# A change to a kernel

A Trainium2 kernel in raw Bass. Each change is traced through the code before it is run; then its result is given, and at the end why.

## The inputs

From the reference program:

~~~python
kernel_name = 'mk_xattn_ffn_d1_seqx_r4_30f332'
~~~

The reference program's inputs, by name, type and shape:

~~~text
x: float32 [8, 100, 256]
ctx_1024: float32 [8, 361, 256]
L0_xattn_Wq: float32 [256, 256]
L0_xattn_bq: float32 [256]
L0_xattn_Wk: float32 [256, 256]
L0_xattn_bk: float32 [256]
L0_xattn_Wv: float32 [256, 256]
L0_xattn_bv: float32 [256]
L0_xattn_Wo: float32 [256, 256]
L0_xattn_bo: float32 [256]
L0_ffn_router_w: float32 [256, 8]
L0_ffn_expert_bias: float32 [8]
L0_ffn_w1: float32 [8, 256, 256]
L0_ffn_w2: float32 [8, 256, 256]
L0_ffn_w3: float32 [8, 256, 256]
L0_ffn_sw1: float32 [256, 256]
L0_ffn_sw2: float32 [256, 256]
L0_ffn_sw3: float32 [256, 256]
~~~

## The kernel

This version passes the check below. Parts that the changes do not touch are left out, as marked.

~~~python
from contextlib import ExitStack
from typing import Any, NamedTuple
import numpy as np
import concourse.bass as bass
from concourse import mybir
F32 = mybir.dt.float32
F32R = mybir.dt.float32r
BF16 = mybir.dt.bfloat16
I32 = mybir.dt.int32
U32 = mybir.dt.uint32
ACT = mybir.ActivationFunctionType
ALU = mybir.AluOpType
AX_X = mybir.AxisListType.X
P = 128
BANK = 512
EPS = 1e-5
PARTS = 3
RUNS = [(0, 3, 0), (1, 3, 48), (2, 1, 99)]
PASSES = [(0, 0), (1, 0), (0, 1)]
FIRST = 16512
class Step(NamedTuple):
    pair: Any
    odd: int
    @property
    def n(self):
        return 2 * self.pair + self.odd
    def plus(self, k):
        return Step(self.pair + (self.odd + k) // 2, (self.odd + k) % 2)
def at(n):
    return Step(n // 2, n % 2)
def row(ap, n):
    return ap[bass.ds(n, 1)].rearrange("a r c -> (a r) c")
def row_of(ap, n):
    return ap[bass.ds(n, 1)].rearrange("a c -> (a c)")
def wait_count(eng, sem, count):
    if isinstance(count, int) and count <= 0:
        return
    eng.wait_ge(sem, count)
def xattn_ffn(nc, x, ctx_in, wq, bq, wk, bk, wv, bv, wo, bo, router_w, expert_bias,
              w1, w2, w3, sw1, sw2, sw3, out):
    B, SQ, D = x.shape
    SK = ctx_in.shape[1]
    H = 16
    HD = D // H
    E, _, F = w1.shape
    KC = D // P
    FC = F // P
    TC = (SK + P - 1) // P
    SKP = TC * P
    LAST = SK - (TC - 1) * P
    SKE = SK + SK % 2
    HG = 4
    G = H // HG
    GQ = HG * SQ
    COPIES = sum(k for _, k, _ in RUNS)
    ROWS = COPIES * HD + PARTS
    ONES = 96
    NT = B * SQ
    HALF = NT // 2
    HB = B // 2
    HM = H // KC
    SCALE = HD ** -0.5
    S_BANKS = TC
    TOPK = 2
    BLOCKS = (TOPK * NT + E * (P - 1)) // P
    VK = 8
    VB = E * VK
    UP = KC * 2 * F
    EW = 2 * UP + KC * 2 * D
    IDTOP = 4095
    FAR = 64
    XG, XB, YB = 8, 3, 4
    with ExitStack() as ctx:
        def place(offset, name, shape, dt=F32):
            return nc.alloc_sbuf_tensor_at(name, shape, dt, offset=offset)
        SIZE = {F32: 4, F32R: 4, I32: 4, U32: 4, BF16: 2}
        top = [FIRST]
        def take(size):
            top[0] += (size + 31) // 32 * 32
            return top[0] - (size + 31) // 32 * 32
        def sb(name, shape, dt=F32):
            size = SIZE[dt]
            for n in shape[1:]:
                size *= n
            return place(take(size), name, shape, dt)
        def sem(name):
            return ctx.enter_context(nc.semaphore(name))
        ONE = 4 * EW
# ... lines 89 to 106 left out
        select = place(middle + 2 * H * HALF, "select", [P, PARTS, HM, ROWS + 1], BF16)
        kp_ahead = place(middle + 2 * H * HALF + 2 * PARTS * HM * (ROWS + 1), "kp_ahead", [P, KC, PARTS, SKE], BF16)
        cx = [place(middle + 2 * ONE + i * 4 * TC * D, f"cx{i}", [P, TC, D]) for i in range(2)]
        kf = place(middle + 2 * ONE + 8 * TC * D, "kf", [P, KC, SKE])
# ... lines 111 to 131 left out
        kr = place(kr_at, "kr", [P, KC, SKE])
        kp = place(kr_at + 2912, "kp", [P, KC, PARTS, SKE], BF16)
        place_onehot = place(kr_at, "place_onehot", [SQ, B * TOPK, P], BF16)
        logitsT = place(kr_at + 4096, "logitsT", [E, NT])
# ... lines 136 to 185 left out
        slot_run = sb("slot_run", [SQ, B, TOPK], I32)
        slot_block = sb("slot_block", [SQ, B, TOPK])
        ids_i = sb("ids_i", [SQ, B, TOPK], I32)
        id_bits = sb("id_bits", [SQ, B, TOPK, 2], I32)
        id_part = sb("id_part", [SQ, B, TOPK, 2])
        count_i = sb("count_i", [P, P], I32)
        count_f = sb("count_f", [P, P])
        earlier = sb("earlier", [SQ, SQ], BF16)
        ones = sb("ones", [SQ, P], BF16)
        start_i = sb("start_i", [P, E, VK], I32)
        starts = sb("starts", [P, E, VK])
        before_v = sb("before_v", [P, VB])
        used = sb("used", [P, VB])
        used_before = sb("used_before", [P, VB])
        block_at = sb("block_at", [P, 1])
        block_id = sb("block_id", [P, BLOCKS])
        id_scale = sb("id_scale", [P, 1])
        part_i = sb("part_i", [P, 1], I32)
        run_i = sb("run_i", [P, 1], I32)
        run_of = sb("run_of", [P, 1])
        same_v = sb("same_v", [P, VB])
        expert_i = sb("expert_i", [P, 1], I32)
        expert_of = sb("expert_of", [P, 1])
        table = sb("table", [P, BLOCKS])
        idsT = sb("idsT", [P, P])
        row_out = sb("row_out", [P, BLOCKS], I32)
        row_in = sb("row_in", [P, BLOCKS], I32)
        block_expert = sb("block_expert", [1, BLOCKS], I32)
        table_seen = sb("table_seen", [1, 2])
        q_dram = nc.dram_tensor("q_parts", [PARTS, D, NT], BF16, kind="Internal").ap()
        xn_dram = nc.dram_tensor("xn_rows", [NT, D], F32, kind="Internal").ap()
        y_dram = nc.dram_tensor("expert_rows", [NT * TOPK, D], F32, kind="Internal").ap()
        k_dram = [nc.dram_tensor(f"k_parts{i}", [KC, PARTS, HD, HM, SKE], BF16, kind="Internal").ap() for i in range(3)]
        bank = [ctx.enter_context(nc.psum_tensor(f"bank{i}", [P, BANK], F32)) for i in range(8)]
        s_bank = bank[0:3]
        o_bank = bank[3]
        m_bank = bank[4:6]
        MID = range(5, 13)
        max_banks = [4 + h % 2 for h in range(MID.start)]
        max_banks += [(5, 7, 4)[(h - MID.start) % 3] for h in MID]
        max_banks += [4 + (h - MID.stop) % 2 for h in range(MID.stop, H)]
        first_max_banks = [2 + h % 2 for h in range(H)]
        second_max_banks = [4 + h % 2 for h in range(H)]
        first_mt_bank, *mt_bank = [b[ONES:ONES + PARTS, 0:HM * SQ // 2].bitcast(BF16) for b in (bank[1], bank[7], bank[0])]
        g_bank = bank[6:8]
        x2_bank = [(bank[4][:, 0:HALF], bank[5][:, 0:HALF]),
                   (bank[4][:, 0:2 * SQ], bank[4][:, 2 * SQ:4 * SQ]),
                   (bank[4][:, 0:SQ], bank[4][:, SQ:2 * SQ]),
                   (bank[6][:, 0:SQ], bank[6][:, SQ:2 * SQ])]
        logits_bank = [bank[6][0:E, 0:HALF], bank[5][0:E, 0:2 * SQ], bank[7][0:E, 0:2 * SQ]]
        lg_bank = bank[7][0:SQ, 256:256 + HB * E]
        rank_bank = bank[7][0:SQ, 320:320 + HB * E]
        count_bank = bank[3][:, 0:E]
        ids_bank = bank[6][:, 0:P]
        rows_bank = bank[7][:, 448:448 + BLOCKS]
        expert_bank = bank[7][0:1, 480:480 + BLOCKS]
        u_bank = bank[0:2]
        y_bank = bank[2:4]
        ht_bank = bank[4:6]
        xt_bank = bank[6:8]
        s_ones = sem("ident_base")
        s_ident = sem("ident_ready")
        s_const = sem("consts_ready")
        s_kones = sem("k_stack_ones")
        s_bk_mm = sem("k_bias_reordered")
        s_bk = sem("k_bias_ready")
        s_reorder = sem("reordering_ready")
        s_noshift = sem("shift_rows_zeroed")
        s_qcut = sem("query_cut_chain")
        s_step = sem("shift_chain")
        s_nrm = sem("norm_chain")
        s_apart = sem("wait_apart")
        s_iota = sem("iota_ready")
        d_x = [sem(f"x_in{i}") for i in range(3)]
        d_wkv = [sem("wk_in"), sem("wv_in")]
        d_wq = sem("wq_in")
        d_bias = sem("bias_in")
        d_late = sem("late_consts_in")
        s_wkv_hi = sem("wkv_hi_ready")
        s_wkv_lo = sem("wkv_lo_ready")
        s_vec = sem("vector_chain")
        s_gp = sem("pool_chain")
        s_var = sem("var_ready")
        s_rstd = sem("rstd_ready")
        s_xn = sem("xn_ready")
        s_xt_mm = sem("xn_transposed")
        s_xt = sem("xnT_ready")
        s_q_mm = sem("q_projected")
        s_qf = sem("qf_ready")
        s_qp = sem("q_parts_ready")
        d_q = [sem(f"q_parts_stored{i}") for i in range(2)]
        s_noshift_first = sem("first_shift_rows_zeroed")
        s_sel_zero = sem("select_zeroed")
        s_select = sem("select_ready")
        s_sel_mm = sem("first_stack_selected")
        s_sel_ev = sem("first_stack_evacuated")
        d_qst = [sem(f"q_stack_in{i}") for i in range(2)]
        d_cx = [sem(f"ctx_in{i}") for i in range(2)]
        s_ct_mm = sem("ctx_transposed")
        s_ct_hi = sem("ctxT_hi_ready")
        s_ct_lo = sem("ctxT_lo_ready")
        s_k_mm = sem("k_projected")
        s_k_ev = sem("k_evacuated")
        s_v_mm = sem("v_projected")
        s_v_ev = sem("v_evacuated")
        s_kp = sem("k_parts_ready")
        d_k = [sem(f"k_parts_stored_m{m}") for m in range(KC)]
        d_kst = [[sem(f"k_stack{i}_in_m{m}") for m in range(KC)] for i in range(2)]
        s_bv = sem("bv_spread")
        s_bias_mm = sem("bv_times_wo_done")
        s_bias = sem("output_bias_ready")
        s_m_mm = sem("max_scores_done")
        s_m_rd = sem("max_reduced")
        s_mp = sem("shift_parts_ready")
        s_mt_mm = sem("shift_transposed")
        s_mt_ev = sem("shift_evacuated")
        s_s_mm = sem("scores_done")
        s_exp = sem("exp_done")
        s_pv = sem("pv_done")
        s_sums = sem("sums_evacuated")
        s_sums_mm = sem("sums_transposed")
        s_norm = sem("heads_normalised")
        s_ht_mm = sem("heads_transposed")
        s_ht = sem("headsT_ready")
        s_o_mm = sem("attn_out_done")
        s_o_ev = sem("attn_out_added")
        s_xn2 = sem("xn2_ready")
        s_x2_mm = sem("xn2_transposed")
        s_x2_hi = sem("xn2T_hi_ready")
        s_x2_lo = sem("xn2T_lo_ready")
        s_rw_hi = sem("router_w_hi_ready")
        s_rw_lo = sem("router_w_lo_ready")
        s_lt_mm = sem("logitsT_done")
        s_lt = sem("logitsT_ready")
        s_lg_mm = sem("logits_done")
        s_lg = sem("logits_shifted")
        s_ex = sem("router_exp_done")
        s_chosen = sem("experts_chosen")
        s_csum = sem("chosen_summed")
        s_rank_mm = sem("ranks_done")
        s_count_mm = sem("counts_done")
        s_onehot = sem("onehots_ready")
        s_ids_mm = sem("ids_done")
        s_ids = sem("ids_evacuated")
        s_table = sem("table_ready")
        s_rows_mm = sem("rows_done")
        s_rows = sem("rows_ready")
        s_expert = sem("block_experts_ready")
        s_rconst = sem("router_consts_ready")
        d_xn = sem("xn_rows_stored")
        d_w = [sem(f"w_in{i}") for i in range(E + 1)]
        s_w_hi = sem("w_hi_ready")
        s_w_hi_act = sem("w_hi_ready_by_act")
        s_w = sem("w_ready")
        d_g = [sem(f"rows_in{i}") for i in range(XG)]
        s_tx = sem("rows_transposed")
        s_xhi = sem("rowsT_hi_ready")
        s_xlo = sem("rowsT_lo_ready")
        s_up = sem("up_done")
        s_sil = sem("silu_done")
        s_h = sem("hidden_ready")
        s_th = sem("hidden_transposed")
        s_hhi = sem("hT_hi_ready")
        s_hlo = sem("hT_lo_ready")
        s_dn = sem("down_done")
        s_yc = sem("down_lo_evacuated")
        s_y = sem("y_ready")
        d_s = [sem(f"rows_out{i}") for i in range(YB)]
        d_yb = [sem(f"expert_rows_in{b}") for b in range(B)]
        s_first = sem("first_expert_added")
        s_acc = sem("y_added")
        d_out = sem("out_stored")
        LATE = 5
        def chunk_order(g):
            return [1, 2, 0] if g % G == 0 else [0, 1, 2]
        QUERIES = [range(1), range(1, HB), range(HB, B)]
        LN2 = [range(0, 2), range(2, HB), range(HB, B - 2), range(B - 2, B - 1), range(B - 1, B)]
        X2 = [range(HB), range(HB, B - 2), range(B - 2, B - 1), range(B - 1, B)]
        ROUTE = [range(HB), range(HB, B)]
        FRONT = 4
        units = [(0, b) for b in range(FRONT)] + [(1, r) for r in range(BLOCKS)] + [(0, b) for b in range(FRONT, B)]
        UNITS = len(units)
        LN2_HI_OF = [1, 1, 1, 1, 2, 2, 3, 4]
        EXP0 = S_BANKS
        PV0 = 2
        O0 = 2
        xnT_banks = (0, 2, 6)
        q_banks = (2, 0, 6)
        block = ctx.enter_context(nc.Block())
        def half_batches(half):
            return range(half * HB, half * HB + HB)
        def query_cols(g):
            return slice(QUERIES[g][0] * SQ, (QUERIES[g][-1] + 1) * SQ)
        def tokens(part, c, first, last):
            half = first // HALF
            return xT_part[half][part][:, c, first - half * HALF:last - half * HALF]
        def queries(b, first, last, heads):
            cols = slice(b.n % HB * SQ, (b.n % HB + 1) * SQ)
            return qst[b.n // HB][first:last, heads, cols]
        def kp_of(b):
            return kp_ahead if b.n == 1 else kp
        def kp_free(b):
            return 16 * (b.n - (b.n in (1, 2)))
        def shift_bank(b, m):
            return first_mt_bank if b.n == 0 and m == 0 else mt_bank[m]
        def wkv_columns(t, i, by):
            t = t[:, i, :, :].rearrange("p c n -> p (c n)")
            if i:
                return t
            order = "p (m h d) -> p m d h" if by == "h" else "p (m d h) -> p m d h"
            return t.rearrange(order, h=HM, d=HD)
        def weight_parts(e):
            w, raw = (ws, ws_raw) if e == E else (wb, wb_raw)
            i = 0 if e == E else e
            down = [t[:, i, 2 * UP:EW].rearrange("p (c k n) -> p c k n", c=FC, k=2) for t in (w, raw)]
            return ((w[:, i, 0:UP], w[:, i, UP:2 * UP], raw[:, i, UP:2 * UP]),
                    (down[0][:, :, 0, :], down[0][:, :, 1, :], down[1][:, :, 1, :]))
        @block.sync
        def _(sp):
            def load_ctx(b):
                wait_count(sp, s_ct_mm, KC * (b.n - 1))
                sp.dma_start(cx[b.odd][:, 0:TC - 1, :], row(ctx_in, b.n)[0:(TC - 1) * P, :].rearrange(
                    "(c p) d -> p c d", p=P)).then_inc(d_cx[b.odd], 16)
                sp.dma_start(cx[b.odd][0:LAST, TC - 1, :], row(ctx_in, b.n)[(TC - 1) * P:SK, :]).then_inc(d_cx[b.odd], 16)
            def store_k(b, m):
                sp.wait_ge(s_kp, KC * b.n + m + 1)
                sp.dma_start(k_dram[b.n % 3][m].rearrange("k d h t -> (d h) k t"), kp_of(b)[:, m, :, :]).then_inc(d_k[m], 16)
            def stack_k(b, m):
                sp.wait_ge(d_k[m], 16 * (b.n + 1))
                sp.sem_inc(s_apart, 1)
                if b.n >= 2:
                    sp.wait_ge(s_s_mm, TC * (G * (b.n - 2) + G // KC * (m + 1)))
                    sp.sem_inc(s_apart, 1)
                for _, parts, first in RUNS:
                    sp.dma_start(kst[b.odd][first:first + parts * HD, m * HM:(m + 1) * HM, :],
                                 k_dram[b.n % 3][m][0:parts].rearrange("k d h t -> (k d) h t")
                                 ).then_inc(d_kst[b.odd][m], 16)
            def store_q(half, m):
                cols = query_cols(half + 1)
                sp.wait_ge(s_qp, KC * (half + 1) + m + 1)
                sp.dma_start(q_dram[:, m * P:(m + 1) * P, cols].rearrange("q p t -> p q t"),
                             qp[:, :, m, cols]).then_inc(d_q[half], 16)
            def stack_q_parts(half):
                built = 0 if half else SQ
                cols = slice(half * HALF + built, (half + 1) * HALF)
                sp.wait_ge(d_q[half], 16 * KC)
                for part, copies, first in RUNS:
                    for k in range(copies):
                        sp.dma_start(qst[half][first + k * HD:first + (k + 1) * HD, :, built:HALF],
                                     q_dram[part, :, cols].rearrange("(h d) t -> d h t", d=HD)).then_inc(d_qst[half], 16)
            def load_weights(e):
                if e < 3:
                    sp.wait_ge(s_wkv_lo, 2)
                    sp.wait_ge(s_bias, 1)
                    sp.wait_ge(d_q[1], 16 * KC)
                elif e < 5:
                    sp.wait_ge(s_s_mm, TC * G * HB)
                elif e == 5:
                    sp.wait_ge(s_ct_mm, KC * B)
                    sp.wait_ge(s_kp, KC * B)
                elif e < E:
                    sp.wait_ge(s_s_mm, TC * G * (B - E + e + 1))
                raw, i = (ws_raw, 0) if e == E else (wb_raw, e)
                up_raw = raw[:, i, UP:2 * UP].rearrange("p (c w n) -> p c w n", c=KC, w=2)
                down_raw = raw[:, i, 2 * UP:EW].rearrange("p (c k n) -> p c k n", c=FC, k=2)
                first, second, third = (sw1, sw3, sw2) if e == E else (w1[e], w3[e], w2[e])
                for dst, w in ((up_raw[:, :, 0, :], first), (up_raw[:, :, 1, :], second), (down_raw[:, :, 1, :], third)):
                    sp.dma_start(dst, w.rearrange("(c p) n -> p c n", p=P)).then_inc(d_w[e], 16)
            def load_x(g):
                batches = slice(QUERIES[g][0], QUERIES[g][-1] + 1)
                for first, last in ((0, 96), (96, SQ)):
                    sp.dma_start(x_all[first:last, batches, :], x[batches, first:last, :].rearrange("b q d -> q b d")
                                 ).then_inc(d_x[g], 16)
            def store_rows(batches):
                first, last = batches[0], batches[-1] + 1
                sp.wait_ge(s_xn2, last)
                sp.dma_start(xn_dram[first * SQ:last * SQ, :].rearrange("(b q) d -> q b d", q=SQ),
                             xn[:, first:last, :]).then_inc(d_xn, 16)
            sp.dma_start(x_all[:, 0, :], x[0]).then_inc(d_x[0], 16)
            sp.dma_start(wkv_sb[:, 0, :, :], wk.rearrange("(c p) n -> p c n", p=P)).then_inc(d_wkv[0], 16)
            sp.wait_ge(s_const, 2)
            load_ctx(at(0))
            sp.dma_start(wq_sb[:, :, :], wq.rearrange("(c p) n -> p c n", p=P)).then_inc(d_wq, 16)
            sp.dma_start(bq_col[:, :], bq.rearrange("(c p) -> p c", p=P), allow_slow_non_contiguous=True).then_inc(d_bias, 16)
            sp.dma_start(bk_col[:, :], bk.rearrange("(c p) -> p c", p=P), allow_slow_non_contiguous=True).then_inc(d_bias, 16)
            load_ctx(at(1))
            load_x(1)
            sp.dma_start(wkv_sb[:, 1, :, :], wv.rearrange("(c p) n -> p c n", p=P)).then_inc(d_wkv[1], 16)
            load_ctx(at(2))
            load_x(2)
            sp.dma_start(wo_sb[:, :, :], wo.rearrange("(c p) n -> p c n", p=P)).then_inc(d_late, 16)
            sp.dma_start(bv_col[:, :], bv.rearrange("(c p) -> p c", p=P), allow_slow_non_contiguous=True).then_inc(d_late, 16)
            sp.dma_start(bo_rows[:, :], bo.partition_broadcast(SQ)).then_inc(d_late, 16)
            sp.dma_start(rw_sb[:, :, :], router_w.rearrange("(c p) e -> p c e", p=P)).then_inc(d_late, 16)
            sp.dma_start(eb_row[:, :], expert_bias.partition_broadcast(SQ)).then_inc(d_late, 16)
            load_ctx(at(3))
            sp.wait_ge(s_kones, 2)
            store_k(at(0), 0)
            stack_k(at(0), 0)
            store_k(at(0), 1)
            stack_k(at(0), 1)
            store_k(at(1), 0)
            store_q(0, 0)
            store_q(0, 1)
            store_k(at(1), 1)
            stack_q_parts(0)
            stack_k(at(1), 0)
            stack_k(at(1), 1)
            store_k(at(2), 0)
            store_k(at(2), 1)
            def iteration(i, weights):
                if i.n + 4 < B:
                    load_ctx(i.plus(4))
                if i.n == 1:
                    for m in range(KC):
                        store_q(1, m)
                stack_k(i.plus(2), 0)
                if i.n == 0:
                    stack_k(i.plus(2), 1)
                if i.n + 3 < B:
                    for m in range(KC):
                        store_k(i.plus(3), m)
                if i.n:
                    stack_k(i.plus(2), 1)
                if weights is not None:
                    load_weights(weights)
                if i.n == 1:
                    stack_q_parts(1)
            for n, e in enumerate((E, None, 0, 1, 2, 3)):
                iteration(at(n), e)
            load_weights(4)
            load_weights(5)
            store_rows(LN2[0])
            store_rows(LN2[1])
            load_weights(6)
            store_rows(LN2[2])
            store_rows(LN2[3])
            load_weights(7)
            store_rows(LN2[4])
            for i in range(YB):
                sp.wait_ge(d_s[i], 16 * (BLOCKS // YB))
            for b in range(B):
                sp.dma_start(yb[:, b, :, :], y_dram[b * SQ * TOPK:(b + 1) * SQ * TOPK, :].rearrange(
                    "(q k) d -> q k d", k=TOPK)).then_inc(d_yb[b], 16)
            for b in range(B):
                sp.wait_ge(s_acc, b + 1)
                sp.dma_start(out[b], x_all[:, b, :]).then_inc(d_out, 16)
            sp.wait_ge(d_out, 16 * B)
        @block.gpsimd
        def _(gp):
            gp.memset(ident[:, :], 0.0).then_inc(s_ones, 1)
            gp.memset(identb[:, :], 0.0).then_inc(s_ones, 1)
            gp.wait_ge(s_ones, 2)
            for t in (ident, identb):
                gp.affine_select(out=t[:, :], in_=t[:, :], compare_op=ALU.not_equal, fill=1.0, base=0,
                                 pattern=[[-1, P]], channel_multiplier=1).then_inc(s_ident, 1)
            gp.memset(half_neg[:, :], -0.5).then_inc(s_gp, 1)
            pair_of_ones = float(np.array([0x3F803F80], np.uint32).view(np.float32)[0])
            gp.wait_ge(s_gp, 1)
            def ones_rows(i):
                gp.memset(kst[i][ONES:ROWS, :, :].rearrange("r h t -> r (h t)").bitcast(F32), pair_of_ones).then_inc(s_kones, 1)
            def rstd_of(round_, batches):
                cols = slice(batches[0], batches[-1] + 1)
                gp.wait_ge(s_var, round_)
                gp.tensor_tensor(rstd[:, cols], var_eps[:, cols], half_neg[0:SQ, cols], ALU.pow).then_inc(s_rstd, 1)
            def cut_query(g, m):
                cols = query_cols(g)
                gp.wait_ge(s_qf, KC * g + m + 1)
                gp.tensor_tensor(qr[:, m, cols], qf[:, m, cols], qp[:, 0, m, cols], ALU.subtract).then_inc(s_qcut, 1)
                gp.wait_ge(s_qcut, 2 * m + 1)
                gp.tensor_copy(qp[:, 1, m, cols], qr[:, m, cols]).then_inc(s_qcut, 1)
                gp.wait_ge(s_qcut, 2 * m + 2)
                gp.tensor_tensor(qp[:, 2, m, cols], qr[:, m, cols], qp[:, 1, m, cols], ALU.subtract).then_inc(s_qp, 1)
            def numbers():
                gp.iota(count_i[:, :], pattern=[[1, P]], base=0, channel_multiplier=0).then_inc(s_iota, 1)
                gp.iota(start_i[:, :, :], pattern=[[0, E], [P, VK]], base=0, channel_multiplier=0).then_inc(s_iota, 1)
                gp.iota(part_i[:, :], pattern=[[0, 1]], base=0, channel_multiplier=1).then_inc(s_iota, 1)
                gp.iota(ids_i[:, :, :], pattern=[[-SQ * TOPK, B], [-1, TOPK]], base=IDTOP, channel_multiplier=-TOPK
                        ).then_inc(s_iota, 1)
                gp.wait_ge(s_rconst, 1)
                gp.affine_select(out=earlier[:, :], in_=earlier[:, :], compare_op=ALU.is_gt, fill=0.0, base=0,
                                 pattern=[[1, SQ]], channel_multiplier=-1).then_inc(s_iota, 1)
            gp.wait_ge(s_gp, 1)
            ones_rows(0)
            gp.wait_ge(s_kones, 1)
            rstd_of(1, QUERIES[0])
            gp.wait_ge(s_rstd, 1)
            gp.wait_ge(s_xn, 1)
            ones_rows(1)
            gp.wait_ge(s_kones, 2)
            def split_part(b, m):
                parts = kp_of(b)
                n = 2 * (KC * b.n + m) + 1
                gp.wait_ge(s_k_ev, KC * b.n + m + 1)
                gp.tensor_tensor(kr[:, m, :], kf[:, m, :], parts[:, m, 0, :], ALU.subtract).then_inc(s_gp, 1)
                gp.wait_ge(s_gp, n + 1)
                wait_count(gp, d_k[m], kp_free(b))
                gp.sem_inc(s_apart, 1)
                gp.tensor_copy(parts[:, m, 1, :], kr[:, m, :]).then_inc(s_gp, 1)
                gp.wait_ge(s_gp, n + 2)
                gp.tensor_tensor(parts[:, m, 2, :], kr[:, m, :], parts[:, m, 1, :], ALU.subtract).then_inc(s_kp, 1)
            def split_k(b):
                for m in range(KC):
                    split_part(b, m)
            cuts = [0]
            def cut_piece(e, n):
                upper, lower, raw = weight_parts(e)[n]
                cuts[0] += 1
                gp.tensor_copy(upper, raw).then_inc(s_w_hi, 1)
                gp.wait_ge(s_w_hi, cuts[0])
                ins = gp.tensor_tensor(lower, raw, upper.bitcast(F32), ALU.subtract)
                if n:
                    ins.then_inc(s_w, 1)
            def cut_weights(e, shifts=0):
                gp.wait_ge(d_w[e], 48)
                for n in range(2):
                    wait_count(gp, s_mp, shifts + n if shifts else 0)
                    cut_piece(e, n)
            split_part(at(0), 0)
            rstd_of(2, QUERIES[1])
            gp.wait_ge(s_rstd, 2)
            split_part(at(0), 1)
            split_k(at(1))
            split_k(at(2))
            rstd_of(3, QUERIES[2])
            gp.wait_ge(s_rstd, 3)
# ... lines 612 to 642 left out
            def gather(r):
                wait_count(gp, s_tx, r - XG + 1)
                gp.indirect_dma_start(out=xg[r % XG][:, :], out_offset=None, in_=xn_dram,
                                      in_offset=bass.IndirectOffsetOnAxis(ap=row_in[:, r:r + 1].bitcast(U32), axis=0),
                                      bounds_check=NT - 1, oob_is_err=False).then_inc(d_g[r % XG], 16)
            def scatter(r):
                gp.wait_ge(s_y, FRONT + r + 1)
                gp.indirect_dma_start(out=y_dram,
                                      out_offset=bass.IndirectOffsetOnAxis(ap=row_out[:, r:r + 1].bitcast(U32), axis=0),
                                      in_=yr[r % YB][:, :], in_offset=None,
                                      bounds_check=NT * TOPK - 1, oob_is_err=False).then_inc(d_s[r % YB], 16)
# ... lines 654 to 662 left out
        def _(act):
            act.sem_inc(s_exp, EXP0)
            def ctx_hi(b):
                wait_count(act, s_v_mm, 2 * (b.n - 1) if b.n > 1 else 0)
                for c in range(KC):
                    act.wait_ge(s_ct_mm, KC * b.n + c + 1)
                    act.activation(ct_part[b.odd][0][:, c, :], m_bank[c][:, 0:SKP], ACT.Copy).then_inc(s_ct_hi, 1)
            def xn_transposed(g):
                for c in range(KC):
                    act.wait_ge(s_xt_mm, KC * g + c + 1)
                    act.activation(xnT[:, c, query_cols(g)], bank[xnT_banks[g] + c][:, 0:len(QUERIES[g]) * SQ],
                                   ACT.Copy).then_inc(s_xt, 1)
            def query(g, m):
                src = bank[q_banks[g] + m][:, 0:len(QUERIES[g]) * SQ]
                act.wait_ge(s_q_mm, KC * g + m + 1)
                act.activation(qf[:, m, query_cols(g)], src, ACT.Identity, bias=bq_col[:, m:m + 1])
                act.activation(qp[:, 0, m, query_cols(g)], src, ACT.Identity, bias=bq_col[:, m:m + 1]).then_inc(s_qf, 1)
            def evacuate_k(b, m):
                wait_count(act, s_kp, KC * (b.n - 1) + m + 1)
                wait_count(act, d_k[m], kp_free(b))
                act.wait_ge(s_k_mm, KC * b.n + m + 1)
                act.activation(kf[:, m, :], g_bank[m][:, 0:SKE], ACT.Identity, bias=bk_order[:, m:m + 1])
                act.activation(kp_of(b)[:, m, 0, :], g_bank[m][:, 0:SKE], ACT.Identity,
                               bias=bk_order[:, m:m + 1]).then_inc(s_k_ev, 1)
# ... lines 687 to 696 left out
            def evacuate_shift(b, m):
                act.wait_ge(s_mt_mm, KC * b.n + m + 1)
                act.activation(queries(b, ONES, ONES + PARTS, slice(m * HM, (m + 1) * HM)),
                               shift_bank(b, m).rearrange("s (h q) -> s h q", h=HM), ACT.Copy).then_inc(s_mt_ev, 1)
            def exponentials(b, g, evacuate_next=False):
                act.wait_ge(s_pv, G * b.n + g - 1 + PV0)
                for n, c in enumerate(chunk_order(g)):
                    act.wait_ge(s_s_mm, TC * (G * b.n + g) + n + 1)
                    rows = P if c < TC - 1 else LAST
                    act.activation(probs[g % 2][0:rows, c, :], s_bank[c][0:rows, 0:GQ], ACT.Exp, scale=SCALE).then_inc(s_exp, 1)
                    if n == 1 and evacuate_next:
                        evacuate_shift(b.plus(1), 0)
            def evacuate_sums(b):
                act.wait_ge(s_pv, G * (b.n + 1) + PV0)
                act.activation(sums[:, :], o_bank[:, 0:G * SQ], ACT.Copy).then_inc(s_sums, 1)
            def evacuate_heads(b):
                act.wait_ge(s_ht_mm, b.n + 1)
                act.activation(headsT[:, :, :], g_bank[0][:, 0:KC * SQ].rearrange("p (c q) -> p c q", c=KC),
                               ACT.Copy).then_inc(s_ht, 1)
            def weights_hi(e):
                act.wait_ge(d_w[e], 48)
                for upper, _, raw in weight_parts(e):
                    ins = act.activation(upper, raw, ACT.Copy)
                ins.then_inc(s_w_hi_act, 1)
            def xn2_hi(n):
                cols = (X2[n][0] * SQ, (X2[n][-1] + 1) * SQ)
                act.wait_ge(s_x2_mm, n + 1)
                for c in range(KC):
                    ins = act.activation(tokens(0, c, *cols), x2_bank[n][c], ACT.Copy)
                ins.then_inc(s_x2_hi, 1)
            def logits_transposed(n):
                cols = (slice(0, HALF), slice(HALF, (B - 2) * SQ), slice((B - 2) * SQ, NT))[n]
                act.wait_ge(s_lt_mm, n + 1)
                act.activation(logitsT[:, cols], logits_bank[n], ACT.Copy).then_inc(s_lt, 1)
            def router_exp(n):
                batches = slice(ROUTE[n][0], ROUTE[n][-1] + 1)
                act.wait_ge(s_lg, n + 1)
                act.activation(ex[:, batches, :], logits[:, batches, :], ACT.Exp).then_inc(s_ex, 1)
            def silu(u):
                rows = P if units[u][0] else SQ
                act.wait_ge(s_up, u + 1)
                wait_count(act, s_h, u - 1)
                act.activation(sil[u % 2][0:rows, :], u_bank[u % 2][0:rows, 0:F], ACT.Silu).then_inc(s_sil, 1)
            def hidden_hi(u):
                rows = P if units[u][0] else SQ
                act.wait_ge(s_th, u + 1)
                wait_count(act, s_dn, u - 1)
                act.activation(hTb[u % 2][0][:, :, 0:rows],
                               ht_bank[u % 2][:, 0:FC * P].rearrange("p (c t) -> p c t", c=FC)[:, :, 0:rows],
                               ACT.Copy).then_inc(s_hhi, 1)
            def rows_hi(r):
                act.wait_ge(s_tx, r + 1)
                wait_count(act, s_up, FRONT + r - XB + 1)
                act.activation(xTb[r % XB][0][:, :, :], xt_bank[r % 2][:, 0:KC * P].rearrange("p (c t) -> p c t", c=KC),
                               ACT.Copy).then_inc(s_xhi, 1)
            def down_lo(u):
                if units[u][0]:
                    act.wait_ge(s_dn, u + 1)
                    wait_count(act, s_y, u - 1)
                    act.activation(yc[u % 2][:, :], y_bank[u % 2][:, D:2 * D], ACT.Copy).then_inc(s_yc, 1)
            def first_stack(n):
                act.wait_ge(s_sel_mm, n + 1)
                act.activation(qst[0][0:ROWS, n * HG:(n + 1) * HG, 0:SQ],
                               bank[n][0:ROWS, 0:GQ].rearrange("s (h q) -> s h q", h=HG),
                               ACT.Copy).then_inc(s_sel_ev, 1)
            def wkv_hi(i):
                act.wait_ge(d_wkv[i], 16)
                act.activation(wkv_columns(wkv_part[0], i, "d"), wkv_columns(wkv_sb, i, "h"), ACT.Copy).then_inc(s_wkv_hi, 1)
# ... lines 765 to 873 left out
        def _(pe):
            def ctx_transposes(b):
                pe.wait_ge(d_cx[b.odd], 32 * (b.pair + 1))
                wait_count(pe, s_m_rd, H * (b.n - 2))
                for c in range(KC):
                    for t in range(TC):
                        mm = pe.transpose(m_bank[c][:, t * P:(t + 1) * P], cx[b.odd][:, t, c * P:(c + 1) * P], ident[:, :])
                    mm.then_inc(s_ct_mm, 1)
# ... lines 882 to 917 left out
            def max_scores(b, h, banks=max_banks):
                if banks[h] in banks[:h]:
                    last = max(k for k in range(h) if banks[k] == banks[h])
                    pe.wait_ge(s_m_rd, H * b.n + last + 1)
                pe.matmul(bank[banks[h]][0:SQ, 0:SK], queries(b, 0, ROWS, h), kst[b.odd][0:ROWS, h, 0:SK],
                          start=True, stop=True).then_inc(s_m_mm, 1)
            def shift_transpose(b, m):
                pe.wait_ge(s_mp, KC * b.n + m + 1)
                if m == 0 and b.n > 1:
                    pe.wait_ge(s_m_rd, H * b.n + MID.stop)
                for h in range(HM):
                    mm = pe.transpose(shift_bank(b, m)[:, h * SQ:(h + 1) * SQ], mp[m][:, :, h], identb[0:SQ, 0:SQ])
                mm.then_inc(s_mt_mm, 1)
            def scores(b, g, n):
                c = chunk_order(g)[n]
                first, last = c * P, min((c + 1) * P, SK)
                pe.wait_ge(s_exp, TC * (G * b.n + g - 1) + chunk_order(g - 1).index(c) + 1 + EXP0)
                for j in range(HG):
                    h = HG * g + j
                    mm = pe.matmul(s_bank[c][0:last - first, j * SQ:(j + 1) * SQ], kst[b.odd][0:ROWS, h, first:last],
                                   queries(b, 0, ROWS, h), start=True, stop=True)
                mm.then_inc(s_s_mm, 1)
            def context(b, g):
                for n, c in enumerate(chunk_order(g)):
                    pe.wait_ge(s_exp, TC * (G * b.n + g) + n + 1 + EXP0)
                    rows = P if c < TC - 1 else LAST
                    for j in range(HG):
                        mm = pe.matmul(o_bank[32 * j:32 * j + 32, g * SQ:(g + 1) * SQ],
                                       vaug[b.odd][0:rows, c, HG * g + j, :], probs[g % 2][0:rows, c, j * SQ:(j + 1) * SQ],
                                       start=(n == 0), stop=(n == TC - 1))
                mm.then_inc(s_pv, 1)
            def transpose_sums(b):
                pe.wait_ge(s_sums, b.n + 1)
                for g in range(G):
                    mm = pe.transpose(o_bank[0:SQ, g * P:(g + 1) * P], sums[:, g * SQ:(g + 1) * SQ], ident[:, :])
                mm.then_inc(s_sums_mm, 1)
            def transpose_heads(b, bank_free):
                pe.wait_ge(s_norm, b.n + 1)
                pe.wait_ge(*bank_free)
                rows = heads_q[:, :, :].rearrange("q h d -> q (h d)")
                for c in range(KC):
                    mm = pe.transpose(g_bank[0][:, c * SQ:(c + 1) * SQ], rows[:, c * P:(c + 1) * P], ident[0:SQ, 0:SQ])
                mm.then_inc(s_ht_mm, 1)
            def attn_out(b):
                pe.wait_ge(s_ht, b.n + 1)
                for c in range(KC):
                    mm = pe.matmul(g_bank[0][0:SQ, 0:D], headsT[:, c, :], wo_sb[:, c, :], start=(c == 0), stop=(c == KC - 1))
                mm.then_inc(s_o_mm, 1)
            pe.sem_inc(s_pv, PV0)
            pe.wait_ge(s_ident, 2)
            def xn_transposes(g):
                pe.wait_ge(s_xn, QUERIES[g][-1] + 1)
                for c in range(KC):
                    for j, b in enumerate(QUERIES[g]):
                        mm = pe.transpose(bank[xnT_banks[g] + c][:, j * SQ:(j + 1) * SQ], xn[:, b, c * P:(c + 1) * P],
                                          ident[0:SQ, 0:SQ])
                    mm.then_inc(s_xt_mm, 1)
            def query(g, m):
                if m == 0:
                    pe.wait_ge(d_wq, 16)
                    pe.wait_ge(s_xt, KC * (g + 1))
                for c in range(KC):
                    mm = pe.matmul(bank[q_banks[g] + m][:, 0:len(QUERIES[g]) * SQ], wq_sb[:, c, m * P:(m + 1) * P],
                                   xnT[:, c, query_cols(g)], start=(c == 0), stop=(c == KC - 1))
                mm.then_inc(s_q_mm, 1)
            def select_heads(n):
                m = n // 2
                pe.wait_ge(s_qp, m + 1)
                for j in range(HG):
                    for part in range(PARTS):
                        mm = pe.matmul(bank[n][0:ROWS, j * SQ:(j + 1) * SQ], select[:, part, n * HG % HM + j, 0:ROWS],
                                       qp[:, part, m, 0:SQ], start=(part == 0), stop=(part == PARTS - 1))
                mm.then_inc(s_sel_mm, 1)
# ... lines 991 to 1032 left out
            def bias_product():
                pe.wait_ge(s_bv, 1)
                pe.wait_ge(s_qf, 3 * KC)
                for c in range(KC):
                    mm = pe.matmul(g_bank[1][0:SQ, D:2 * D], bv_wide[:, c, :], wo_sb[:, c, :], start=(c == 0), stop=(c == KC - 1))
                mm.then_inc(s_bias_mm, 1)
# ... lines 1039 to 1062 left out
            def logits_transposes(n):
                pe.wait_ge(s_lt, (1, 3)[n])
                for j, b in enumerate(ROUTE[n]):
                    mm = pe.transpose(lg_bank[:, j * E:(j + 1) * E], logitsT[:, b * SQ:(b + 1) * SQ], ident[0:E, 0:E])
                mm.then_inc(s_lg_mm, 1)
# ... lines 1068 to 1225 left out
            def ids(n):
                pe.wait_ge(s_onehot, n + 1)
                first, last = ROUTE[n][0] * TOPK, (ROUTE[n][-1] + 1) * TOPK
                for j in range(first, last):
                    mm = pe.matmul(ids_bank, block_onehot[:, j, :, :].rearrange("q k v -> q (k v)"), place_onehot[:, j, :],
                                   start=(j == 0), stop=(j == B * TOPK - 1))
                if n == 1:
                    mm.then_inc(s_ids_mm, 1)
            def block_rows():
                pe.wait_ge(s_table, 1)
                pe.matmul(expert_bank, expert_of[:, :], table[:, :], start=True, stop=True)
                pe.wait_ge(s_ids, 1)
                pe.matmul(rows_bank, idsT[:, :], table[:, :], start=True, stop=True).then_inc(s_rows_mm, 1)
            def rows_transposes(r):
                pe.wait_ge(d_g[r % XG], 16 * (r // XG + 1))
                if r == 1:
                    pe.wait_ge(s_expert, 1)
                wait_count(pe, s_xlo, r - 1)
                for c in range(KC):
                    mm = pe.transpose(xt_bank[r % 2][:, c * P:(c + 1) * P], xg[r % XG][:, c * P:(c + 1) * P], ident[:, :])
                mm.then_inc(s_tx, 1)
# ... lines 1247 to 1264 left out
            def hidden_transposes(u):
                rows = P if units[u][0] else SQ
                pe.wait_ge(s_h, u + 1)
                wait_count(pe, s_hlo, u - 1)
                for c in range(FC):
                    mm = pe.transpose(ht_bank[u % 2][:, c * P:c * P + rows], hid[u % 2][0:rows, c * P:(c + 1) * P],
                                      ident[0:rows, 0:rows])
                mm.then_inc(s_th, 1)
# ... lines 1273 to 1328 left out
        def _(ve):
            chain = [0]
            def link(ins):
                chain[0] += 1
                ins.then_inc(s_vec, 1)
                ve.wait_ge(s_vec, chain[0])
            ve.sem_inc(s_o_ev, O0)
            for i in range(2):
                ve.memset(cx[i][:, TC - 1, :], 0.0).then_inc(s_const, 1)
# ... lines 1338 to 1343 left out
            def row_stats(b):
                r = x_all[:, bass.ds(b, 1), :].rearrange("q a d -> q (a d)")
                return ve.bn_stats(stats[:, bass.ds(b, 1), :].rearrange("q a s -> q (a s)"), r)
            def var_and_eps(batches):
                first, last = batches[0], batches[-1]
                for b in batches:
                    ins = row_stats(b)
                link(ins)
                for b in batches:
                    ins = ve.bn_aggr(mv[:, b, :], stats[:, b, :])
                link(ins)
                ve.tensor_scalar(var_eps[:, first:last + 1], mv[:, first:last + 1, 1], EPS, None, ALU.add).then_inc(s_var, 1)
            def normalise_x(ready, round_, batches):
                ve.wait_ge(s_rstd, round_)
                for b in batches:
                    ve.tensor_scalar(xn[:, b, :], x_all[:, b, :], mv[:, b, 0:1], rstd[:, b:b + 1],
                                     ALU.subtract, ALU.mult).then_inc(ready, 1)
            def cut_query(g, m):
                cols = query_cols(g)
                ve.wait_ge(s_qf, KC * g + m + 1)
                link(ve.tensor_tensor(qr[:, m, cols], qf[:, m, cols], qp[:, 0, m, cols], ALU.subtract))
                link(ve.tensor_copy(qp[:, 1, m, cols], qr[:, m, cols]))
                ve.tensor_tensor(qp[:, 2, m, cols], qr[:, m, cols], qp[:, 1, m, cols], ALU.subtract).then_inc(s_qp, 1)
            def ctx_lo(b):
                for c in range(KC):
                    ve.wait_ge(s_ct_hi, KC * b.n + c + 1)
                    ve.tensor_tensor(ct_part[b.odd][1][:, c, :], m_bank[c][:, 0:SKP],
                                     ct_part[b.odd][0][:, c, :].bitcast(F32), ALU.subtract).then_inc(s_ct_lo, 1)
            def reduce_max(b, h, banks=max_banks):
                ve.wait_ge(s_m_mm, H * b.n + h + 1)
                ve.tensor_reduce(negm[:, h:h + 1, 0], bank[banks[h]][0:SQ, 0:SK], AX_X, ALU.max,
                                 negate=True).then_inc(s_m_rd, 1)
# ... lines 1376 to 1403 left out
            def router_runs():
                link(ve.tensor_scalar(run_i[:, :], part_i[:, :], VB - 1, None, ALU.bitwise_and))
                link(ve.tensor_copy(run_of[:, :], run_i[:, :]))
                ve.tensor_scalar(same_v[:, :], count_f[:, 0:VB], run_of[:, 0:1], float(-FAR), ALU.is_equal, ALU.mult)
                link(ve.tensor_scalar(before_v[:, :], count_f[:, 0:VB], run_of[:, 0:1], None, ALU.is_lt))
                ve.tensor_tensor(before_v[:, :], before_v[:, :], same_v[:, :], ALU.add)
                ve.tensor_copy(id_part[:, :, :, :], id_bits[:, :, :, :])
                link(ve.tensor_scalar(expert_of[0:VB, :], expert_i[0:VB, :], 1.0 / FAR, None, ALU.mult))
            def maxima_and_shifts(b, before=False, banks=max_banks, first=0):
                for h in range(first, H):
# ... lines 1414 to 1418 left out
                    if h == HM and b.n == 1:
                        ve.wait_ge(s_bias_mm, 1)
                        link(ve.tensor_tensor(out_bias[:, :], g_bank[1][0:SQ, D:2 * D], bo_rows[:, :], ALU.add))
                        ve.sem_inc(s_bias, 1)
                    if h == 5 and before:
                        add_bias(b.plus(-2))
# ... lines 1425 to 1437 left out
            def normalise(b):
                ve.wait_ge(s_sums_mm, b.n + 1)
                both = o_bank[0:SQ, 0:2 * D].rearrange("q (h w) -> q h w", h=H)
                ve.reciprocal(rden[:, :], both[:, :, 0]).then_inc(s_nrm, 1)
                ve.wait_ge(s_nrm, b.n + 1)
                ve.tensor_tensor(heads_q[:, :, :], both[:, :, HD:2 * HD],
                                 rden[:, :].unsqueeze(2).to_broadcast([SQ, H, HD]), ALU.mult).then_inc(s_norm, 1)
            def add_bias(b):
                link(ve.tensor_tensor(x_all[:, b.n, :], x_all[:, b.n, :], out_bias[:, :], ALU.add))
            def add_attn_out(b):
                ve.wait_ge(s_o_mm, b.n + 1)
                row = x_all[:, bass.ds(b.n, 1), :].rearrange("q a d -> q (a d)")
                ve.tensor_tensor(row, g_bank[0][0:SQ, 0:D], row, ALU.add).then_inc(s_o_ev, 1)
            def weights_lo(i):
                ve.wait_ge(s_wkv_hi, i + 1)
                ve.tensor_tensor(wkv_columns(wkv_part[1], i, "d"), wkv_columns(wkv_sb, i, "h"),
                                 wkv_columns(wkv_part[0].bitcast(F32), i, "d"), ALU.subtract).then_inc(s_wkv_lo, 1)
            def values_pad(i):
                ve.memset(vaug[i][:, :, :, :], 1.0).then_inc(s_const, 1)
# ... lines 1457 to 1479 left out
            def iteration(i, project=True, maxima=True, before=True):
                if project:
                    ctx_lo(i.plus(3))
                if maxima:
                    maxima_and_shifts(i.plus(1), before)
                elif before:
                    normalise(i.plus(-1))
            def xn2_lo(n):
                cols = (X2[n][0] * SQ, (X2[n][-1] + 1) * SQ)
                ve.wait_ge(s_x2_hi, n + 1)
                for c in range(KC):
                    ins = ve.tensor_tensor(tokens(1, c, *cols), x2_bank[n][c], tokens(0, c, *cols).bitcast(F32),
                                           ALU.subtract)
                ins.then_inc(s_x2_lo, 1)
# ... lines 1494 to 1510 left out
            def span(n):
                return slice(ROUTE[n][0], ROUTE[n][-1] + 1)
            def wide(t, n):
                return t[:, span(n)].unsqueeze(2).to_broadcast([SQ, len(ROUTE[n]), E])
            def shift_logits(n):
                ve.wait_ge(s_lg_mm, n + 1)
                lg = lg_bank.rearrange("q (b e) -> q b e", e=E)
                link(ve.tensor_reduce(rowmax[:, span(n)], lg, AX_X, ALU.max))
                ve.tensor_tensor(logits[:, span(n), :], lg, wide(rowmax, n), ALU.subtract).then_inc(s_lg, 1)
            def scores_of(n):
                many = len(ROUTE[n])
                ve.wait_ge(s_ex, n + 1)
                link(ve.tensor_reduce(esum[:, span(n)], ex[:, span(n), :], AX_X, ALU.add))
                link(ve.reciprocal(erec[:, span(n)], esum[:, span(n)]))
                link(ve.tensor_tensor(score[:, span(n), :], ex[:, span(n), :], wide(erec, n), ALU.mult))
                link(ve.tensor_tensor(biased[:, span(n), :], score[:, span(n), :],
                                      eb_row[:, :].unsqueeze(1).to_broadcast([SQ, many, E]), ALU.add))
            def top_of(n):
                for b in ROUTE[n]:
                    ins = ve.max(top8[:, b, :], biased[:, b, :])
                link(ins)
                for b in ROUTE[n]:
                    ins = ve.max_index(top8_i[:, b, :], top8[:, b, :], biased[:, b, :])
                link(ins)
            def choose(n):
                for b in ROUTE[n]:
                    ins = ve.tensor_tensor(is12[:, b, :, :], count_f[0:SQ, 0:E].unsqueeze(1).to_broadcast([SQ, TOPK, E]),
                                           top8_i[:, b, 0:TOPK].unsqueeze(2).to_broadcast([SQ, TOPK, E]), ALU.is_equal)
                link(ins)
                ve.tensor_tensor(chosen[:, span(n), :], is12[:, span(n), 0, :], is12[:, span(n), 1, :],
                                 ALU.add).then_inc(s_chosen, 1)
# ... lines 1542 to 1554 left out
            def onehots(n):
                first, last = ROUTE[n][0] * TOPK, (ROUTE[n][-1] + 1) * TOPK
                many = last - first
                if n == 0:
                    for m in range(KC):
                        ve.wait_ge(d_k[m], 16 * B)
                    ve.wait_ge(s_pv, G * (B - 1) + PV0)
                def pairs(t):
                    return t[:, :, :].rearrange("q b k -> q (b k)")[:, first:last]
                ve.tensor_tensor(place_onehot[:, first:last, :], count_f[0:SQ, :].unsqueeze(1).to_broadcast([SQ, many, P]),
                                 pairs(slot_place).unsqueeze(2).to_broadcast([SQ, many, P]), ALU.is_equal)
                link(ve.tensor_tensor(block_hit[:, 0:many, :], count_f[0:SQ, 0:VB].unsqueeze(1).to_broadcast([SQ, many, VB]),
                                      pairs(slot_block).unsqueeze(2).to_broadcast([SQ, many, VB]), ALU.is_equal))
            def block_onehots(n):
                first, last = ROUTE[n][0] * TOPK, (ROUTE[n][-1] + 1) * TOPK
                many = last - first
                for k in range(2):
                    ins = ve.tensor_tensor(block_onehot[:, first:last, k, :], block_hit[:, 0:many, :],
                                           id_part[:, :, :, :].rearrange("q b j k -> q (b j) k")[:, first:last, k:k + 1]
                                           .to_broadcast([SQ, many, VB]), ALU.mult)
                ins.then_inc(s_onehot, 1)
            def gates_of(n):
                for k in range(TOPK):
                    ins = ve.tensor_tensor(picked[:, span(n), k, :], is12[:, span(n), k, :], score[:, span(n), :], ALU.mult)
                link(ins)
                ve.tensor_reduce(gate12[:, span(n), :], picked[:, span(n), :, :], AX_X, ALU.add)
            def block_table():
                ve.wait_ge(s_count_mm, 1)
                link(ve.tensor_tensor(used[:, :].rearrange("p (e k) -> p e k", k=VK),
                                      count_bank.unsqueeze(2).to_broadcast([P, E, VK]), starts[:, :, :], ALU.is_gt))
                link(ve.tensor_tensor(used_before[:, :], used[:, :], before_v[:, :], ALU.mult))
                link(ve.tensor_reduce(block_at[:, :], used_before[:, :], AX_X, ALU.add))
                ve.tensor_scalar(table[:, :], block_id[:, :], block_at[:, 0:1], id_scale[:, 0:1], ALU.is_equal,
                                 ALU.mult).then_inc(s_table, 1)
            def block_rows():
                ve.wait_ge(s_rows_mm, 1)
                ve.tensor_scalar(row_out[:, :], rows_bank, -1.0, float(IDTOP), ALU.mult, ALU.add).then_inc(s_rows, 1)
                ve.wait_ge(s_rows, 1)
                link(ve.tensor_scalar(row_in[:, :], row_out[:, :], 1, None, ALU.logical_shift_right))
                ve.tensor_scalar(row_in[:, :], row_in[:, :], NT - 1, None, ALU.min).then_inc(s_rows, 1)
                ve.tensor_copy(block_expert[:, :], expert_bank).then_inc(s_expert, 1)
            def hidden(u):
                rows = P if units[u][0] else SQ
                ve.wait_ge(s_sil, u + 1)
                wait_count(ve, s_th, u - 1)
                ve.tensor_tensor(hid[u % 2][0:rows, :], u_bank[u % 2][0:rows, F:2 * F], sil[u % 2][0:rows, :],
                                 ALU.mult).then_inc(s_h, 1)
            def hidden_lo(u):
                rows = P if units[u][0] else SQ
                ve.wait_ge(s_hhi, u + 1)
                ve.tensor_tensor(hTb[u % 2][1][:, :, 0:rows],
                                 ht_bank[u % 2][:, 0:FC * P].rearrange("p (c t) -> p c t", c=FC)[:, :, 0:rows],
                                 hTb[u % 2][0][:, :, 0:rows].bitcast(F32), ALU.subtract).then_inc(s_hlo, 1)
            def rows_lo(r):
                ve.wait_ge(s_xhi, r + 1)
                ve.tensor_tensor(xTb[r % XB][1][:, :, :], xt_bank[r % 2][:, 0:KC * P].rearrange("p (c t) -> p c t", c=KC),
                                 xTb[r % XB][0][:, :, :].bitcast(F32), ALU.subtract).then_inc(s_xlo, 1)
# ... lines 1612 to 1621 left out
            def weights_lo_of(e):
                ve.wait_ge(s_w_hi_act, e - 5)
                for upper, lower, raw in weight_parts(e):
                    ins = ve.tensor_tensor(lower, raw, upper.bitcast(F32), ALU.subtract)
                ins.then_inc(s_w, 1)
# ... lines 1627 to 1693 left out
_INS = ['x', 'ctx_1024', 'L0_xattn_Wq', 'L0_xattn_bq', 'L0_xattn_Wk', 'L0_xattn_bk', 'L0_xattn_Wv', 'L0_xattn_bv',
        'L0_xattn_Wo', 'L0_xattn_bo', 'L0_ffn_router_w', 'L0_ffn_expert_bias', 'L0_ffn_w1', 'L0_ffn_w2', 'L0_ffn_w3',
        'L0_ffn_sw1', 'L0_ffn_sw2', 'L0_ffn_sw3']
def kernel(**inputs):
# ... lines 1698 to 1703 left out
    for name in _INS:
        a = _np.ascontiguousarray(inputs[name])
        arrays[f"in_{name}_dram"] = a
        args.append(nc.dram_tensor(f"in_{name}_dram", a.shape, _mybir.dt.from_np(a.dtype), kind="ExternalInput").ap())
    shape = _np.shape(inputs['x'])
    args.append(nc.dram_tensor("out_0_dram", shape, _mybir.dt.float32, kind="ExternalOutput").ap())
    xattn_ffn(nc, *args)
    r = _run(nc, [arrays], core_ids=[0])
    return r.results[0]["out_0_dram"]
~~~

## The check

Each version is built for the chip and then run in the instruction-level simulator with its race detector on. The run must end, and the outputs must be finite and agree with the reference within bounds. A version can fail by a data race, a semaphore race, a deadlock, NaN or inf, wrong values, a read of memory that it has not written, or a refusal by the build. The simulator fills memory that was never written with NaN and refuses most reads of bytes that still belong to an earlier tile. The race detector takes semaphore waits and drains, with what follows from them, as order. Queue order serves between TensorE's matmuls and transposes, except in the row-tile case below; on another engine it does not order a compute instruction's write after an earlier compute instruction's read, whatever the distance. It also counts as data races, when nothing orders them, two engines on one PSUM bank and 32-partition quadrant, reads included; two matmuls from different row tiles of one tiling mode into one bank and quadrant; and two Pool instructions in which different Q7 cores both read or both write the same 16 partitions, the cores being counted from each operand's start partition. A wait on an engine's compute instruction covers its earlier compute instructions. Most reads of SBUF or PSUM bytes last written under another tensor's name are refused, padding included.

## Change 1, to the kernel above

~~~diff
--- before.py
+++ after.py
@@ -383,9 +383,9 @@
             cols = slice(b.n % HB * SQ, (b.n % HB + 1) * SQ)
             return qst[b.n // HB][first:last, heads, cols]
         def kp_of(b):
-            return kp_ahead if b.n == 1 else kp
+            return kp_ahead if b.n in (1, 3) else kp
         def kp_free(b):
-            return 16 * (b.n - (b.n in (1, 2)))
+            return 16 * (b.n - (1 if 1 <= b.n <= 4 else 0))
         def shift_bank(b, m):
             return first_mt_bank if b.n == 0 and m == 0 else mt_bank[m]
         def wkv_columns(t, i, by):
@@ -408,6 +408,8 @@
                     "(c p) d -> p c d", p=P)).then_inc(d_cx[b.odd], 16)
                 sp.dma_start(cx[b.odd][0:LAST, TC - 1, :], row(ctx_in, b.n)[(TC - 1) * P:SK, :]).then_inc(d_cx[b.odd], 16)
             def store_k(b, m):
+                wait_count(sp, d_k[m], 16 * b.n)
+                sp.sem_inc(s_apart, 1)
                 sp.wait_ge(s_kp, KC * b.n + m + 1)
                 sp.dma_start(k_dram[b.n % 3][m].rearrange("k d h t -> (d h) k t"), kp_of(b)[:, m, :, :]).then_inc(d_k[m], 16)
             def stack_k(b, m):
~~~

### Trace

1. Hunks.
 - `kp_of(b)`: batch 3 moves from `kp` to `kp_ahead`, for ScalarE writes, Pool writes and the store DMA.
 - `kp_free(b)`: the counts on `d_k[m]` for b=0..7 become 0, 0, 16, 32, 48, 80, 96, 112. Before they were 0, 0, 16, 48, 64, 80, 96, 112, so only b=3 and b=4 change.
 - `store_k`: adds `wait_count(sp, d_k[m], 16 * b.n)` and `sp.sem_inc(s_apart, 1)`.

2. Who used each buffer last? The users of `kp` are 0, 2, 4, 5, 6, 7; those of `kp_ahead` are 1 and 3. Batch 2 needs store 0 (16), batch 3 needs store 1 (32), batch 4 needs store 2 (48) and batch 5 needs store 4 (80). The new function gives exactly these. `evacuate_k` waits before writing part 0, and `split_part` waits before writing parts 1 and 2. Both read `kp_of(b)`, so they switch together with `store_k`.

3. Can a count be filled by the wrong DMA? The Trainium skill's DMA page warns that two transfers in flight on one semaphore can fill a threshold together. Count 32 for b=3: store 2 is issued only after `stack_k(at(1), m)` waits 32. Count 48 for b=4: iteration 0 runs `stack_k(2, 0)` and `stack_k(2, 1)`, each waiting 48, before `store_k(3, m)`. The new wait repeats 48 there. So 48 means that stores 0, 1 and 2 have all landed.

4. Iteration 1 is the delicate one: `stack_k(3, 0)` waits `d_k[0]` >= 64, then come `store_k(4, 0)`, `store_k(4, 1)` and `stack_k(3, 1)`. Store (4,1) precedes the wait of 64 on `d_k[1]`. Formerly `s_kp` for batch 4 implied 64, since Pool waited for it; now Pool waits only 48. Could stores (3,1) and (4,1) be in flight together and let `stack_k(3, 1)` read DRAM too early? The added `wait_count(sp, d_k[m], 16 * b.n)` requires 64 before store (4,1) is issued. That closes it.

5. Does the new wait deadlock? The first stores wait 0 (skipped), then 16 for store 1, issued after both stacks of batch 0. In iteration n, store (n+3, m) waits 16(n+3), and store (n+2, m) was already issued: for n=0 in the prologue, for n=1..4 in iteration n-1. The last is b=7 waiting 112, with store 6 issued in iteration 3. Data DMAs need nothing further once issued. `s_apart` is not waited on in any printed line.

6. `kf` and `kr`: does earlier progress on batches 3 and 4 overwrite them? ScalarE still waits `wait_count(act, s_kp, KC * (b.n - 1) + m + 1)` before writing `kf[:, m, :]`. Pool's last read of `kr[:, m, :]` and `kf` is no later than that `s_kp` increment, and Pool's next write waits `s_k_ev`. This chain does not involve `d_k`. The single-source ScalarE writes and Pool copies have the same dtype and shape as before.

7. `k_dram[b.n % 3]`: does store 4 overwrite bytes of stack 1 too early? For m=0, `stack_k(3, 0)` has already waited on scores of batch 1 through group 1, which read those stacked keys. For m=1 the order passes through the maximum scores of batch 1, whose PE schedule is left out. The removed 64 concerned store 3 and not stack 1, so it supplied no direct completion of that read. Store 3 onto `k_dram[0]` follows the score waits of batch 0 in iteration 0.

8. Does `kp_ahead` still belong to K at batch 3? It begins right after `select`, so those two are disjoint. `cx` begins at `middle + 2 * ONE` and `load_weights(5)` waits on context transposes and `s_kp`, which suggests that expert 5 starts there and that experts 3 and 4 cover `kp_ahead`; the placement itself is left out. Their loads wait `s_s_mm` >= TC*G*HB in iteration 5 and after, long after `stack_k(3, m)` saw 64 in iteration 1. Even experts 0 to 2 load from iteration 2 onward, after both those waits. The shared expert loads in iteration 0, into `ws`, whose placement is also left out. All three parts of batch 3 are written anew under the name `kp_ahead` before the store reads them.

9. Late aliases: `place_onehot` and `logitsT` lie on `kr`/`kp`. `onehots` waits `d_k[m]` >= 16*B. Batches 5 to 7 keep their counts, so the late K buffer use is the same. The relaxed counts at b=3 and b=4 remove only knowledge of stores 2 and 3, which targets neither buffer being written.

10. Weighing: no fault follows from the printed lines. The riskiest access is `stack_k(3, 1)` reading `k_dram[0][1]` with store 4 already queued, and the new wait in `store_k` closes it. The remaining doubt is a hidden alias of `kp_ahead` between batches 1 and 3. The forecast is a pass.

Verdict before the run: it passes the check (chance of passing: 87 in 100).

### Result

The version passed the check. It also gave the right result on a Trainium2 chip.

## Why change 1 passed

A near version failed with a semaphore race:

~~~text
SemaphoreRace: SP (I-309) waits for semaphore $153 k_parts_stored_m1 >= 64, which can be met by SP (I-286) (incremented it to 64) and also by SP (I-307) (incremented it to 80): on hardware the wait may pass after either.
~~~

From that version to this one:

~~~diff
--- before.py
+++ after.py
@@ -409,4 +409,6 @@
                 sp.dma_start(cx[b.odd][0:LAST, TC - 1, :], row(ctx_in, b.n)[(TC - 1) * P:SK, :]).then_inc(d_cx[b.odd], 16)
             def store_k(b, m):
+                wait_count(sp, d_k[m], 16 * b.n)
+                sp.sem_inc(s_apart, 1)
                 sp.wait_ge(s_kp, KC * b.n + m + 1)
                 sp.dma_start(k_dram[b.n % 3][m].rearrange("k d h t -> (d h) k t"), kp_of(b)[:, m, :, :]).then_inc(d_k[m], 16)
~~~

The change lets batches 3 and 4 start earlier: `kp_free(3)` falls from 48 to 32 and `kp_free(4)` from 64 to 48. Buffer reuse stays right, because `kp_ahead` was last stored for batch 1 (32) and `kp` for batch 2 (48).

The weak place is iteration 1. SP issues `store_k(i.plus(3), m)` for batch 4 before `stack_k(i.plus(2), 1)` waits for `d_k[1]` to reach 64. Before the change, Pool could finish batch 4's parts only after its own wait for 64, so `s_kp` ordered store 4 behind store 3. With 48, that order is gone.

The near version's message shows this: the wait on `k_parts_stored_m1 >= 64` can be met by I-286 (to 64) or I-307 (to 80), likely batch 3's and batch 4's stores of m=1. The line `wait_count(sp, d_k[m], 16 * b.n)` in `store_k` makes SP wait for 64 before issuing store 4.

The ambiguity rule comes from the message. The Trainium skill's DMA page gives the hardware reason: 16 engines add to the semaphore independently, so two DMAs in flight can fill one threshold before the first has landed.

The trace in hindsight. The forecast was right. Step 4 decided it: it found store (4,1) issued ahead of the wait for 64 in `stack_k(3, 1)`, saw that Pool's old wait had supplied the order, and named the added line. The near version's message confirms that semaphore and that count. Step 7, for m=1, rests on a left-out PE schedule, and step 8 on a left-out placement of the expert weights and `ws`. The pass settles both for the simulator's checks. The chip's right result shows no harm in that run and proves no order.

To carry over. When a relaxed buffer-reuse wait lets a later DMA store be issued sooner, check every wait on the shared completion semaphore, on any engine, that the store's increment could meet in place of an earlier store's, and, where the store is not otherwise ordered after that wait or after the increments that it counts, make the store wait for the previous one's full count or issue it after that wait.
